# A change to a kernel

A Trainium2 kernel in raw Bass. Each change is traced through the code before it is run; then its result is given, and at the end why.

## The inputs

From the reference program:

~~~python
kernel_name = 'mk_adj_resnorm_d4_adj_r2_d38b7b'
~~~

The reference program's inputs, by name, type and shape:

~~~text
x: float32 [4096, 128]
adj: float32 [4096, 4096]
L0_gnn_W1: float32 [128, 128]
L0_gnn_b1: float32 [128]
L0_gnn_W2: float32 [128, 128]
L0_gnn_b2: float32 [128]
L1_gnn_Wq: float32 [128, 128]
L1_gnn_bq: float32 [128]
L1_gnn_Wk: float32 [128, 128]
L1_gnn_bk: float32 [128]
L1_gnn_Wv: float32 [128, 128]
L1_gnn_bv: float32 [128]
L1_gnn_Ws: float32 [128, 128]
L1_gnn_bs: float32 [128]
L1_gnn_Wb: float32 [384, 1]
L2_gnn_W: float32 [128, 128]
L2_gnn_b: float32 [128]
L3_gnn_d_list: float32 [3, 4096]
L3_gnn_weight: float32 [128, 128]
L3_gnn_filt: float32 [3, 4096]
L3_gnn_bias: float32 [128]
~~~

## The kernel

This version passes the check below. Parts that the changes do not touch are left out, as marked.

~~~python
from contextlib import ExitStack
import concourse.bass as bass
from concourse import mybir
from concourse.alu_op_type import AluOpType as ALU
ds = bass.ds
N, F, P = 4096, 128, 128
NB = N // P
CH = 512
BPC = CH // P
NCH = N // CH
TQ = 4
TC = NB // TQ
K_NEAR = 4
HEADS, C = 4, 32
JD = 3
LN_EPS = 1e-5
SPLIT = 64.0
MASKED = -1e30
# ... lines 19 to 28 stand in the diff
        self.eng, self.sem, self.base, self.turn, self.n = eng, sem, 0, None, 0
    def link(self, ins):
        self.n += 1
        ins.then_inc(self.sem, 1)
        self.eng.wait_ge(self.sem, self.value())
    def value(self):
        if self.turn is None:
            return self.base + self.n
        i, first, per_turn = self.turn
        return i * per_turn + (self.base + self.n - first * per_turn)
    def enter(self, i, first, per_turn):
        self.base, self.n, self.turn = self.base + self.n, 0, (i, first, per_turn)
# ... lines 41 to 44 left out
def graph_layers_kernel(nc, x, adj, W1, b1, W2, b2, Wq, bq, Wk, bk, Wv, bv, Ws, bs, Wb, Wh, bh,
# ... lines 46 to 48 left out
    X_AX = mybir.AxisListType.X
# ... lines 50 to 52 left out
    with ctx:
        def sb(name, shape, dt=f32):
            return ctx.enter_context(nc.sbuf_tensor(name, shape, dt))
        def sem(name):
            return ctx.enter_context(nc.semaphore(name))
        RES = TQ - 1
        xres = sb("xres", [P, NB * F])
# ... lines 60 to 62 left out
        adj_rows = sb("adj_rows", [P, N])
        maskb = sb("maskb", [P, 2, N], bf16)
        yT_sb = sb("yT_sb", [P, 2, CH])
        ident = sb("ident", [P, P])
# ... lines 67 to 69 left out
        wq4 = sb("wq4", [P, HEADS, 4, C])
        wk4 = sb("wk4", [P, HEADS, 4, C])
        bq4 = sb("bq4", [P, HEADS])
        bk4 = sb("bk4", [P, HEADS])
        bias_sb = sb("bias_sb", [P, 6, F])
        wb_sb = sb("wb_sb", [P, 3 * F])
# ... lines 76 to 105 left out
        gat = adj_rows[:, 0:2 * K_NEAR * F].rearrange("p (s n f) -> p s n f", s=2, n=K_NEAR)
        near_u = adj_rows[:, 2 * CH:4 * CH].rearrange("p (b f) -> p b f", f=F)
        e_tx = sb("e_tx", [P, 2 * CH])
        e_t, e_exp = e_tx[:, 0:CH], e_tx[:, CH:2 * CH]
        e_cq = sb("e_cq", [P, 2 * CH])
        e_c, e_q = e_cq[:, 0:CH], e_cq[:, CH:2 * CH]
# ... lines 112 to 114 left out
        oc = sb("oc", [P, 2, CH])
        xst = sb("xst", [P, 2, F])
        xTst = sb("xTst", [P, 2, P])
# ... lines 118 to 125 stand in the diff
        den4 = sb("den4", [P, HEADS])
        rden4 = sb("rden4", [P, HEADS])
        oTs = sb("oTs", [P, HEADS, P])
        cat = e_tx[:, 0:6 * F].rearrange("p (s n) -> p s n", s=2)
        cat_t = oc[:, 0, 0:3 * F]
        gate_z = sb("gate_z", [P, 1])
        gate_e = sb("gate_e", [P, 1])
        gate_b = sb("gate_b", [P, 1])
        att = sb("att", [P, F])
        xr_new = oc[:, 1, 0:F]
        o_sum = oc[:, 1, F:2 * F]
        st6 = sb("st6", [P, 6])
        mv = sb("mv", [P, 2])
        a_std = sb("a_std", [P, 1])
        a_rstd = sb("a_rstd", [P, 1])
        PS = ctx.enter_context(nc.psum_tensor("PS", [P, 8 * CH], f32))
        def bank(b):
            return PS[:, b * CH:(b + 1) * CH]
# ... lines 144 to 152 left out
        kst = R2[:, :].bitcast(f16).rearrange("p (h n) -> p h n", h=HEADS)
        key_rows = [tiles[:, 2, :], tiles[:, 3, :]]
        att_w = [tiles[:, h, :] for h in range(HEADS)]
        V = XA
        W_1, W_2, W_H, W_F, W_Q, W_K, W_V, W_S = (w_sb[:, i, :] for i in range(8))
        B_1, B_2, B_H, B_F, B_V, B_S = (bias_sb[:, i, :] for i in range(6))
# ... lines 159 to 164 left out
        def over_features(vec, n=BPC, f=F):
            return vec.unsqueeze(2).to_broadcast([P, n, f])
# ... lines 167 to 216 left out
        k_stacked = sem("k_stacked")
        mask_rows_in = sem("mask_rows_in")
        mask_ready = sem("mask_ready")
# ... lines 220 to 226 stand in the diff
        q_stacked = sem("q_stacked")
        s_ready = sem("s_ready")
        s_taken = sem("s_taken")
        max_ready = sem("max_ready")
        exp_done = sem("exp_done")
        pt_ready = sem("pt_ready")
        pt_by_act = sem("pt_by_act")
        pt_by_dve = sem("pt_by_dve")
        o_ready = sem("o_ready")
        o_copied = sem("o_copied")
        o_turned = sem("o_turned")
        gate_in = sem("gate_in")
        gate_exp = sem("gate_exp")
        avar_ready = sem("avar_ready")
        astd_ready = sem("astd_ready")
        att_done = sem("att_done")
        passed = sem("passed")
        act_link = sem("act_link")
# ... lines 245 to 264 left out
        def apart(eng):
            eng.sem_inc(passed, 1)
        block = ctx.enter_context(nc.Block())
        @block.sync
        def _(sp):
# ... lines 270 to 272 left out
            def load_rows(j, q):
                src = adj[ds(j * CH, CH), q * TC * P:(q + 1) * TC * P]
# ... lines 275 to 288 left out
            def load_tile(j, q):
                sp.dma_start(tiles16[:, q, :, :, :].rearrange("p a c n -> p (a c n)"),
                             adjT[ds((j * TQ + q) * P, P), :]).then_inc(tile_in[q], 16)
            def slot_free(k, j, q):
                if q < RES:
                    sp.wait_ge(tile_used[q], j + (loads_before(k, q) - (1 if is_kept(k, q) else 0)))
                else:
                    sp.wait_ge(y_ready, j + NCH * k)
# ... lines 297 to 302 left out
            sp.wait_ge(bank_turned, (NCH * TQ - 1) * TC)
            sp.wait_ge(rows_summed, NCH * TQ - 1)
            sp.wait_ge(adjT_out[0], 16)
            load_tile(0, 0)
            sp.wait_ge(bank_turned, NCH * TQ * TC)
            sp.wait_ge(rows_summed, NCH * TQ)
            sp.wait_ge(adjT_out[1], 16)
            load_tile(0, 1)
            for i in range(2):
                sp.wait_ge(adjT_out[i], 16 * NCH * TQ // 2)
                load_tile(0, 2 + i)
            load_rest(K_AGG1)
            for q in range(TQ):
                slot_free(K_AGG2, 0, q)
                if q >= 2:
                    sp.wait_ge(near_found, NB)
                load_tile(0, q)
            load_rest(K_AGG2)
            def load_mask_rows(b):
                sp.dma_start(adj_rows[:, :], adj[ds(b * P, P), :]).then_inc(mask_rows_in, 16)
            sp.wait_ge(att_done, 1)
            load_mask_rows(0)
            with sp.Fori(1, NB) as b:
                sp.wait_ge(mask_ready, b)
                apart(sp)
                load_mask_rows(b)
            def keep_tile(q):
                sp.dma_start(kept[q].rearrange("p a c n -> p (a c n)"), adjT[q * P:(q + 1) * P, :])\
# ... lines 331 to 337 stand in the diff
            for k in (K_HOP1, K_HOP2, K_FRM1, K_FRM2):
                slot_free(k, 0, RES)
                load_tile(0, RES)
                load_rest(k)
            for s in range(2):
                sp.wait_ge(out_stored[s], 16 * NCH // 2)
        @block.gpsimd
        def _(pool):
            pool.memset(ident[:, :], 0.0).then_inc(made, 1)
            pool.wait_ge(made, 1)
            pool.affine_select(out=ident[:, :], in_=ident[:, :], compare_op=ALU.not_equal, fill=1.0,
                               base=0, pattern=[[-1, P]], channel_multiplier=1).then_inc(made, 1)
            fills = [(eps_ln, LN_EPS), (zero1, 0.0), (neg_half, -0.5 * SPLIT ** 2), (ones3, 1.0)]
            fills += [(lo_q[C * r:C * (r + 1)], -1.0 if r >= 2 else 0.0) for r in range(4)]
            fills += [(lo_k[C * r:C * (r + 1)], -1.0 if r % 2 else 0.0) for r in range(4)]
# ... lines 353 to 356 left out
            def gather(b, s):
# ... lines 358 to 360 left out
                apart(pool)
# ... lines 362 to 371 left out
                    pool.wait_ge(u_ready, b - 1)
                    pool.wait_ge(rows_gathered[s], i * (16 * K_NEAR))
                    gather(b, s)
# ... lines 375 to 386 stand in the diff
            pe.wait_ge(fs_summed, 1)
            pe.transpose(PS[:, 0:NB], frm_t[:, 0, :], ident[0:NB, 0:NB]).then_inc(fs_turned, 1)
            pe.wait_ge(deg_ready, 1)
            def turn_tile(j, q, first):
                pe.wait_ge(rows_in[q % 2], j * 32 + 16 * (q // 2 + 1))
                for c in range(TC):
                    if not first:
                        pe.wait_ge(bank_split, j * (TQ * TC) + ((q - 1) * TC + c + 1))
                    for b in range(BPC):
                        src = tiles[:, q % 2, (b * TC + c) * P:(b * TC + c + 1) * P]
                        ins = pe.transpose(PS[:, c * CH + b * P:c * CH + (b + 1) * P], src, ident[:, :])
                    ins.then_inc(bank_turned, 1)
            def turn_chunk(j, first):
                for q in range(TQ):
                    turn_tile(j, q, first and q == 0)
# ... lines 402 to 405 left out
            def product(k):
                X = operand_of[k]
                first_c = NCH * k
                def quarter(j, s, q, head):
# ... lines 410 to 418 left out
                    for c in range(TC):
# ... lines 420 to 424 left out
                        ins = pe.matmul(bank(s), x_lo, t_hi, start=False,
                                        stop=(m == NB - 1 and k != K_AGG2), skip_group_check=True)
                    if q == RES:
                        if k != K_AGG2:
                            ins.then_inc(y_ready, 1)
# ... lines 430 to 480 left out
            def keys(b, first):
                z_hi, z_lo = (part[:, ds(b * P, P)] for part in zT)
                for g in range(NG):
                    if not first:
                        pe.wait_ge(keys_copied, b * NG + (g + 1 - NG))
                    for h in range(GRP // CH):
# ... lines 487 to 491 left out
                        ins = pe.matmul(PS[:, o:o + CH], ones3[:, :], sq3[:, o:o + CH], start=False,
                                        stop=True)
                    ins.then_inc(keys_ready, 1)
# ... lines 495 to 497 left out
            pe.wait_ge(keys_copied, NB * NG)
            product(K_AGG2)
            def kv_chunk(j, s, first):
                pe.wait_ge(kx_staged, j + 1)
                for b in range(BPC):
                    ins = pe.transpose(bank(4 + s)[:, b * P:(b + 1) * P], oc[:, s, b * P:(b + 1) * P],
                                       ident[:, :])
                ins.then_inc(kx_turned, 1)
# ... lines 506 to 508 left out
                for b in range(BPC):
                    ins = pe.matmul(bank(6 + s)[:, b * P:(b + 1) * P], yT_sb[:, s, b * P:(b + 1) * P],
                                    W_V, start=True, stop=True)
                ins.then_inc(v_ready, 1)
                for h in range(HEADS):
                    if not (first and s == 0):
                        pe.wait_ge(k_halved, j * HEADS + (h + 1 - HEADS))
                    pe.matmul(bank(h), wk4[:, h, :, :].rearrange("p r c -> p (r c)"), yT_sb[:, s, :],
                              start=True, stop=True).then_inc(k_ready, 1)
            pe.wait_ge(att_done, 1)
            kv_chunk(0, 0, True)
            kv_chunk(1, 1, True)
            with pe.Fori(1, NCH // 2) as i:
                kv_chunk(i * 2, 0, False)
# ... lines 523 to 615 stand in the diff
            with pe.Fori(1, NB // 2 - 1) as i:
                for s in range(2):
                    for h in range(HEADS):
                        phase(i * 2 + s, s, h, True, True, True)
# ... lines 620 to 626 stand in the diff
        @block.scalar
        def _(act):
            chain = Count(act, act_link)
            act.wait_ge(made, N_MADE)
            def store_tile(t, q):
                act.wait_ge(bank_split, t * TC + TC)
                act.dma_start(adjT[ds(t * P, P), :],
                              tiles16[:, 2 + q % 2, :, :, :].rearrange("p a c n -> p (a c n)"))\
                    .then_inc(adjT_out[q % 2], 16)
            def copy_tile(j, q, first, fresh):
                if not fresh:
                    act.wait_ge(adjT_out[q % 2], j * 32 + 16 * (q // 2))
                for c in range(TC):
                    act.wait_ge(bank_turned, j * (TQ * TC) + (q * TC + c + 1))
                    act.activation(tiles16[:, 2 + q % 2, 0, c, :], bank(c), ACT.Copy, scale=SPLIT)\
# ... lines 642 to 651 left out
            act.activation(deg[:, :], rowsum[:, :], ACT.Sqrt, bias=zero1[:, :]).then_inc(deg_root, 1)
            def product(k):
                first_c = NCH * k
                def chunk(j, s, n_ln, n_sw):
# ... lines 656 to 658 left out
                    if k == K_AGG1:
# ... lines 660 to 665 left out
                        act.sem_inc(zT_ready, 1)
# ... lines 667 to 670 left out
                    if k in (K_AGG2, K_HOP2, K_FRM2):
                        act.wait_ge(var_ready, j + (n_ln + 1))
                        act.activation(e_std[:, :], e_var[:, :], ACT.Sqrt, scale=1.0 / F,
                                       bias=eps_ln[:, :]).then_inc(std_ready, 1)
# ... lines 675 to 684 left out
            def keys(b, s, first):
                if not first:
                    act.wait_ge(near_found, b - 1)
                for g in range(NG):
                    act.wait_ge(keys_ready, b * NG + (g + 1))
                    act.activation(key_rows[s][:, g * GRP:(g + 1) * GRP], PS[:, g * GRP:(g + 1) * GRP],
                                   ACT.Copy).then_inc(keys_copied, 1)
# ... lines 692 to 699 left out
            act.activation(near_t[:, :], near_s[:, :], ACT.Sqrt, bias=zero1[:, :]).then_inc(s_near, 1)
# ... lines 701 to 704 left out
            act.activation(deg[:, :], rdeg2[:, :], ACT.Sqrt, bias=zero1[:, :]).then_inc(deg2_root, 1)
# ... lines 706 to 709 left out
            def kv_chunk(j, s, first):
                act.wait_ge(kx_turned, j + 1)
                if not first:
                    act.wait_ge(k_ready, j * HEADS - HEADS)
                act.activation(yT_sb[:, s, :], bank(4 + s), ACT.Copy).then_inc(kx_copied, 1)
                for h in range(HEADS):
                    r = h % 2
# ... lines 717 to 723 stand in the diff
                                   scale=SPLIT)\
                        .then_inc(k_halved, 1)
            khi = maskb[:, 0, 0:2 * CH].bitcast(f16).rearrange("p (r n) -> p r n", r=2)
            kv_chunk(0, 0, True)
            kv_chunk(1, 1, True)
# ... lines 729 to 744 stand in the diff
                    ins = act.activation(q_hi[:, hh, :], src, ACT.Identity, bias=bq4[:, h:h + 1],
                                   scale=SPLIT)
                ins.then_inc(q_halved, 1)
            def exponentials(v, s, h, i):
                if i == 0:
                    act.wait_ge(max_ready, v + 1)
                w = att_w[h][:, i * EXP:(i + 1) * EXP]
                act.activation(w, w, ACT.Exp, bias=nbias[:, h:h + 1], scale=ATT_SCALE / SPLIT ** 2,
# ... lines 753 to 762 stand in the diff
                act.activation(gate_e[:, :], gate_z[:, :], ACT.Exp, scale=-1.0, bias=zero1[:, :])\
                    .then_inc(gate_exp, 1)
            def root(b):
                act.wait_ge(avar_ready, b + 1)
                act.activation(a_std[:, :], mv[:, 1:2], ACT.Sqrt, bias=eps_ln[:, :]).then_inc(astd_ready, 1)
# ... lines 768 to 793 stand in the diff
                for h in range(HEADS):
                    phase(s, s, h, s > 0, True)
            with act.Fori(1, NB // 2 - 1) as i:
                for s in range(2):
                    for h in range(HEADS):
                        phase(i * 2 + s, s, h, True, True)
# ... lines 800 to 806 stand in the diff
                product(k)
        @block.vector
        def _(dve):
            chain = Count(dve, dve_link)
            link = chain.link
            dve.wait_ge(consts_in, N_CONSTS)
            dve.wait_ge(made, N_MADE)
            link(dve.tensor_tensor(frm_t[:, :, :], frm[:, 0, :, :], frm[:, 1, :, :], ALU.mult))
            link(dve.tensor_tensor(frm_t[:, :, :], frm_t[:, :, :], frm[:, 0, :, :], ALU.mult))
            link(dve.tensor_tensor(frm_t[:, 0, :], frm_t[:, 0, :], frm_t[:, 1, :], ALU.add))
            dve.tensor_tensor(frm_t[:, 0, :], frm_t[:, 0, :], frm_t[:, 2, :], ALU.add).then_inc(fs_summed, 1)
            for h in range(HEADS):
                for w4, w in ((wq4, W_Q), (wk4, W_K)):
                    link(dve.tensor_copy(w4[:, h, :, :], w[:, C * h:C * (h + 1)].unsqueeze(1)
# ... lines 821 to 824 left out
            dve.tensor_copy(fscale[:, :], PS[:, 0:NB]).then_inc(deg_ready, 1)
# ... lines 826 to 831 left out
            def sum_rows(j, q):
                dve.wait_ge(rows_in[q % 2], j * 32 + 16 * (q // 2 + 1))
                dve.tensor_reduce(rs_part[:, q, ds(j * BPC, BPC)],
                                  tiles[:, q % 2, :].rearrange("p (b m) -> p b m", b=BPC),
                                  X_AX, ALU.add).then_inc(rows_summed, 1)
# ... lines 837 to 845 left out
            def split(k, j, src):
                hi, lo = (part[:, ds(j * CH, CH)] for part in operand_of[k])
                link(dve.tensor_scalar(hi, src, SPLIT, None, ALU.mult))
                dve.scalar_tensor_tensor(lo, src, SPLIT, hi, ALU.mult, ALU.subtract).then_inc(x_ready[k], 1)
# ... lines 850 to 974 left out
            def search(b, s):
                dve.wait_ge(keys_copied, b * NG + NG)
# ... lines 977 to 991 left out
            dve.tensor_scalar(near_s[:, :], near_s[:, :], 0.0, 1e-10, ALU.max, ALU.add).then_inc(d_near, 1)
            dve.wait_ge(s_near, 2)
            link(dve.tensor_reduce(rdeg2[:, :], ns, X_AX, ALU.add))
            dve.tensor_tensor(rdeg2[:, :], rdeg2[:, :], rowsum[:, :], ALU.add).then_inc(deg2_ready, 1)
            link(dve.tensor_scalar(near_s[:, :], near_s[:, :], SPLIT ** 2, None, ALU.mult))
            dve.wait_ge(deg2_root, 1)
            link(dve.reciprocal(rdeg2[:, :], deg[:, :]))
            scale_x(K_AGG2, rdeg2)
            product(K_AGG2)
            khi = maskb[:, 0, 0:2 * CH].bitcast(f16).rearrange("p (r n) -> p r n", r=2)
            def stage_chunk(j, s):
                dve.tensor_copy(oc[:, s, :], xres[:, ds(j * CH, CH)]).then_inc(kx_staged, 1)
            def kv_chunk(j, s, nxt):
                if nxt:
# ... lines 1006 to 1008 left out
                dve.tensor_tensor(by_block(V[:, ds(j * CH, CH)]), by_block(bank(6 + s)), over_blocks(B_V),
                                  ALU.add).then_inc(v_taken, 1)
# ... lines 1011 to 1017 stand in the diff
                kv_chunk(i * 2, 0, True)
                kv_chunk(i * 2 + 1, 1, True)
# ... lines 1020 to 1039 stand in the diff
            def stack_queries(b, s, pr):
# ... lines 1041 to 1129 stand in the diff
            chain.leave(NB // 2 - 2)
# ... lines 1131 to 1139 stand in the diff
            for k in (K_HOP1, K_HOP2, K_FRM1, K_FRM2):
                product(k)
_INS = ['x', 'adj', 'L0_gnn_W1', 'L0_gnn_b1', 'L0_gnn_W2', 'L0_gnn_b2', 'L1_gnn_Wq', 'L1_gnn_bq',
# ... lines 1143 to 1163 left out
~~~

## The check

Each version is built for the chip and then run in the instruction-level simulator with its race detector on. The run must end, and the outputs must be finite and agree with the reference within bounds. A version can fail by a data race, a semaphore race, a deadlock, NaN or inf, wrong values, a read of memory that it has not written, or a refusal by the build. The simulator fills memory that was never written with NaN and refuses most reads of bytes that still belong to an earlier tile. The race detector takes semaphore waits and drains, with what follows from them, as order. Queue order serves between TensorE's matmuls and transposes, except in the row-tile case below; on another engine it does not order a compute instruction's write after an earlier compute instruction's read, whatever the distance. It also counts as data races, when nothing orders them, two engines on one PSUM bank and 32-partition quadrant, reads included; two matmuls from different row tiles of one tiling mode into one bank and quadrant; and two Pool instructions in which different Q7 cores both read or both write the same 16 partitions, the cores being counted from each operand's start partition. A wait on an engine's compute instruction covers its earlier compute instructions. Most reads of SBUF or PSUM bytes last written under another tensor's name are refused, padding included.

## Change 1, to the kernel above

~~~diff
--- before.py
+++ after.py
@@ -19,10 +19,13 @@
 ATT_SCALE = 1.0 / float(C) ** 0.5
 GRP = 1024
 NG = N // GRP
-EXP = 2048
+EXP = 1024
 STEPS = NB // 4
-ACT_STEPS = [0, 1, 3, 4, 6, 7]
-DVE_STEPS = [t for t in range(STEPS) if t not in ACT_STEPS]
+DVE_STEPS = [1, 4, 6]
+ACT_STEPS = [t for t in range(STEPS) if t not in DVE_STEPS]
+S_RING = 2
+T_RING = 4
+LAG = 3
 K_AGG1, K_AGG2, K_HOP1, K_HOP2, K_FRM1, K_FRM2 = range(6)
 class Count:
     def __init__(self, eng, sem):
@@ -118,8 +121,8 @@
         q_full = sb("q_full", [P, 2, P])
         q_hi = sb("q_hi", [P, 2, P], f16)
         qst = sb("qst", [P, 2, HEADS, P], f16)
-        pts = e_cq[:, :].rearrange("p (s n) -> p s n", s=2)
-        mx_part = sb("mx_part", [P, NG])
+        pts = [e_c, e_q, yT_sb[:, 0, :], yT_sb[:, 1, :]]
+        mx_part = sb("mx_part", [P, STEPS])
         mx4 = sb("mx4", [P, 2, HEADS])
         nbias = sb("nbias", [P, HEADS])
         den = sb("den", [P, 2, HEADS, N // EXP])
@@ -220,7 +223,6 @@
         xst_ready = sem("xst_ready")
         xT_turned = sem("xT_turned")
         xT_copied = sem("xT_copied")
-        xr_ready = sem("xr_ready")
         xr_taken = sem("xr_taken")
         q_ready = sem("q_ready")
         q_halved = sem("q_halved")
@@ -331,7 +333,7 @@
                     .then_inc(kept_in[q], 16)
             sp.wait_ge(mask_ready, NB)
             keep_tile(0)
-            sp.wait_ge(s_ready, NB * HEADS * NG)
+            sp.wait_ge(s_ready, NB * HEADS * STEPS)
             keep_tile(1)
             keep_tile(2)
             sp.wait_ge(pt_ready, NB * HEADS * STEPS)
@@ -375,12 +377,21 @@
             pool.wait_ge(k_stacked, NCH * HEADS)
             def stage_x(b, s):
                 pool.tensor_copy(xst[:, s, :], xres[:, ds(b * F, F)]).then_inc(xst_ready, 1)
-            stage_x(0, 0)
-            stage_x(1, 1)
+            def mask(b, s):
+                pool.wait_ge(mask_rows_in, b * 16 + 16)
+                apart(pool)
+                pool.tensor_scalar(maskb[:, s, :], adj_rows[:, :], 0.0, MASKED, ALU.is_equal, ALU.mult)\
+                    .then_inc(mask_ready, 1)
+            for s in range(2):
+                stage_x(s, s)
+            mask(1, 1)
             with pool.Fori(1, NB // 2) as i:
                 for s in range(2):
-                    pool.wait_ge(xT_turned, i * 2 + (s - 1))
-                    stage_x(i * 2 + s, s)
+                    b = i * 2 + s
+                    pool.wait_ge(xT_turned, b - 1)
+                    stage_x(b, s)
+                    pool.wait_ge(s_taken, (b - 1) * (HEADS * STEPS))
+                    mask(b, s)
         @block.tensor
         def _(pe):
             pe.wait_ge(made, N_MADE)
@@ -523,93 +534,91 @@
                 kv_chunk(i * 2 + 1, 1, False)
             pe.wait_ge(k_stacked, NCH * HEADS)
             pe.wait_ge(v_taken, NCH)
-            OUT = 6 * CH
-            MISC = 7 * CH
-            def turn_x(b, s, prev):
+            def turn_x(b, s, m):
                 pe.wait_ge(xst_ready, b + 1)
-                if prev:
-                    pe.wait_ge(gate_in, b - 2)
-                pe.transpose(PS[:, MISC:MISC + P], xst[:, s, :], ident[:, :]).then_inc(xT_turned, 1)
-            def queries(b, s, pr):
+                pe.transpose(bank(m)[:, 0:P], xst[:, s, :], ident[:, :]).then_inc(xT_turned, 1)
+            def queries(b, s, pr, m):
                 if pr == 0:
                     pe.wait_ge(xT_copied, b + 1)
-                    pe.matmul(PS[:, MISC:MISC + F], xTst[:, s, :], W_S, start=True,
-                              stop=True).then_inc(xr_ready, 1)
+                    pe.matmul(bank(m)[:, 0:F], xTst[:, s, :], W_S, start=True, stop=True)
                 else:
-                    pe.wait_ge(xr_taken, b + 1)
+                    pe.wait_ge(q_halved, b * 2 + 1)
                 for hh in range(2):
-                    o = MISC + P + hh * P
-                    ins = pe.matmul(PS[:, o:o + P], wq4[:, 2 * pr + hh, :, :].rearrange("p r c -> p (r c)"),
+                    o = P + hh * P
+                    ins = pe.matmul(bank(m)[:, o:o + P],
+                                    wq4[:, 2 * pr + hh, :, :].rearrange("p r c -> p (r c)"),
                                     xTst[:, s, :], start=True, stop=True)
                 ins.then_inc(q_ready, 1)
-            def scores(v, qb, s, h, i, first):
-                if i == 0 and h % 2 == 0:
+            def scores(v, qb, s, h, t, first):
+                if t == 0 and h % 2 == 0:
                     pe.wait_ge(q_stacked, qb * 2 + (h // 2 + 1))
-                if not (first and i < 2):
-                    pe.wait_ge(s_taken, v * NG + (i - 1))
-                for n in range(GRP // CH):
-                    o = i * GRP + n * CH
-                    p_o = (i % 2) * GRP + n * CH
-                    ins = pe.matmul(PS[:, p_o:p_o + CH], qst[:, s, h, :], kst[:, h, o:o + CH],
-                                    start=True, stop=True)
-                ins.then_inc(s_ready, 1)
+                if not (first and t < S_RING):
+                    pe.wait_ge(s_taken, v * STEPS + (t - S_RING + 1))
+                pe.matmul(bank(t % S_RING), qst[:, s, h, :], kst[:, h, t * CH:(t + 1) * CH],
+                          start=True, stop=True).then_inc(s_ready, 1)
             def turn_weights(v, h, t):
-                if t % (STEPS * EXP // N) == 0:
-                    pe.wait_ge(exp_done, v * (N // EXP) + (t * 4 * P // EXP + 1))
+                if t % (EXP // CH) == 0:
+                    pe.wait_ge(exp_done, v * (N // EXP) + (t // (EXP // CH) + 1))
                 for r in range(4):
                     col = (4 * t + r) * P
-                    o = (4 + t % 2) * CH + r * P
-                    ins = pe.transpose(PS[:, o:o + P], att_w[h][:, col:col + P], ident[:, :])
+                    ins = pe.transpose(bank(S_RING + t % T_RING)[:, r * P:(r + 1) * P],
+                                       att_w[h][:, col:col + P], ident[:, :])
                 ins.then_inc(pt_ready, 1)
-            def weigh_values(b, v, h, t, prev):
+            def weigh_values(b, s, v, h, t, prev, prevprev):
                 if t in ACT_STEPS:
                     pe.wait_ge(pt_by_act, v * len(ACT_STEPS) + (ACT_STEPS.index(t) + 1))
                 else:
                     pe.wait_ge(pt_by_dve, v * len(DVE_STEPS) + (DVE_STEPS.index(t) + 1))
                 if t == 0 and h == 0 and prev:
-                    pe.wait_ge(o_copied, b)
+                    if prevprev:
+                        pe.wait_ge(gate_in, b - 1)
+                    else:
+                        pe.wait_ge(q_halved, 4)
                 for r in range(4):
                     m = 4 * t + r
-                    ins = pe.matmul(PS[C * r:C * (r + 1), OUT + h * P:OUT + (h + 1) * P],
+                    ins = pe.matmul(bank(6 + s)[C * r:C * (r + 1), h * P:(h + 1) * P],
                                     V[:, m * F + C * h:m * F + C * (h + 1)],
-                                    pts[:, t % 2, r * P:(r + 1) * P], start=(t == 0),
+                                    pts[t % T_RING][:, r * P:(r + 1) * P], start=(t == 0),
                                     stop=(t == STEPS - 1), skip_group_check=True,
                                     tile_position=(0, C * r))
                 if t == STEPS - 1 and h == HEADS - 1:
                     ins.then_inc(o_ready, 1)
-            def turn_out(b, s, asked):
+            def turn_out(b, m, asked):
                 pe.wait_ge(o_copied, b + 1)
                 if asked:
                     pe.wait_ge(q_halved, b * 2 + 6)
                 for h in range(HEADS):
-                    ins = pe.transpose(PS[:, MISC + h * P:MISC + (h + 1) * P], oTs[:, h, :], ident[:, :])
+                    ins = pe.transpose(bank(m)[:, h * P:(h + 1) * P], oTs[:, h, :], ident[:, :])
                 ins.then_inc(o_turned, 1)
             def phase(b, s, h, prev, prevprev, nxt):
                 v = b * HEADS + h
                 for t in range(STEPS):
+                    if t >= LAG:
+                        weigh_values(b, s, v, h, t - LAG, prev, prevprev)
+                    elif h > 0:
+                        weigh_values(b, s, v - 1, h - 1, STEPS + t - LAG, prev, prevprev)
+                    elif prev:
+                        weigh_values(b - 1, 1 - s, v - 1, HEADS - 1, STEPS + t - LAG, True, True)
                     turn_weights(v, h, t)
-                    if t > 0:
-                        weigh_values(b, v, h, t - 1, prev)
-                    if t % 2 == 0 and (h < 2 or nxt):
+                    if h < 2 or nxt:
                         scores(v + 2, b if h < 2 else b + 1, s if h < 2 else 1 - s, (h + 2) % HEADS,
-                               t // 2, False)
-                    if h == 0 and nxt:
-                        if t == 0:
-                            turn_x(b + 1, 1 - s, prevprev)
-                        if t == 4:
-                            queries(b + 1, 1 - s, 0)
-                    if h == 1:
-                        if t == 0 and nxt:
-                            queries(b + 1, 1 - s, 1)
-                        if t == 5 and prev:
-                            turn_out(b - 1, 1 - s, nxt)
-                weigh_values(b, v, h, STEPS - 1, prev)
-            turn_x(0, 0, False)
-            queries(0, 0, 0)
-            queries(0, 0, 1)
+                               t, False)
+                    if nxt and h == 0 and t == 5:
+                        if prev:
+                            pe.wait_ge(o_copied, b)
+                        else:
+                            pe.wait_ge(q_halved, 2)
+                        turn_x(b + 1, 1 - s, 7 - s)
+                    if nxt and h == 1 and t % 4 == 0:
+                        queries(b + 1, 1 - s, t // 4, 7 - s)
+                    if prev and h == 2 and t == 0:
+                        turn_out(b - 1, 7 - s, nxt)
+            turn_x(0, 0, 7)
+            queries(0, 0, 0, 7)
+            queries(0, 0, 1, 7)
             for v in range(2):
-                for i in range(NG):
-                    scores(v, 0, 0, v, i, v == 0)
+                for t in range(STEPS):
+                    scores(v, 0, 0, v, t, v == 0)
             for s in range(2):
                 for h in range(HEADS):
                     phase(s, s, h, s > 0, False, True)
@@ -620,7 +629,9 @@
             for s in range(2):
                 for h in range(HEADS):
                     phase(NB - 2 + s, s, h, True, True, s == 0)
-            turn_out(NB - 1, 1, False)
+            for t in range(STEPS - LAG, STEPS):
+                weigh_values(NB - 1, 1, NB * HEADS - 1, HEADS - 1, t, True, True)
+            turn_out(NB - 1, 7, False)
             pe.wait_ge(att_done, NB + 1)
             for k in (K_HOP1, K_HOP2, K_FRM1, K_FRM2):
                 product(k)
@@ -717,7 +728,7 @@
                     act.wait_ge(k_ready, j * HEADS + (h + 1))
                     if not (first and s == 0 and h < 2):
                         act.wait_ge(k_stacked, j * HEADS + (h - 1))
-                    act.activation(pts[:, r, :], bank(h), ACT.Identity, bias=bk4[:, h:h + 1],
+                    act.activation(pts[r], bank(h), ACT.Identity, bias=bk4[:, h:h + 1],
                                    scale=SPLIT)\
                         .then_inc(act_link, 1)
                     act.activation(khi[:, r, :], bank(h), ACT.Identity, bias=bk4[:, h:h + 1],
@@ -729,16 +740,18 @@
             with act.Fori(1, NCH // 2) as i:
                 kv_chunk(i * 2, 0, False)
                 kv_chunk(i * 2 + 1, 1, False)
-            def copy_xT(b, s):
+            def copy_xT(b, s, m):
                 act.wait_ge(xT_turned, b + 1)
-                act.activation(xTst[:, s, :], PS[:, 7 * CH:7 * CH + P], ACT.Copy).then_inc(xT_copied, 1)
-            def halve_queries(b, s, pr, first):
+                act.activation(xTst[:, s, :], bank(m)[:, 0:P], ACT.Copy).then_inc(xT_copied, 1)
+            def halve_queries(b, s, pr, m, first):
                 act.wait_ge(q_ready, b * 2 + (pr + 1))
+                if pr == 0:
+                    act.wait_ge(xr_taken, b + 1)
                 if not (first and pr == 0):
                     act.wait_ge(q_stacked, b * 2 + pr)
                 for hh in range(2):
                     h = 2 * pr + hh
-                    src = PS[:, 7 * CH + P + hh * P:7 * CH + P + (hh + 1) * P]
+                    src = bank(m)[:, P + hh * P:P + (hh + 1) * P]
                     act.activation(q_full[:, hh, :], src, ACT.Identity, bias=bq4[:, h:h + 1],
                                    scale=SPLIT)\
                         .then_inc(act_link, 1)
@@ -753,10 +766,10 @@
                                accum_out=den[:, s, h, i:i + 1]).then_inc(exp_done, 1)
             def copy_turned(v, t):
                 act.wait_ge(pt_ready, v * STEPS + (t + 1))
-                act.activation(pts[:, t % 2, :], bank(4 + t % 2), ACT.Copy).then_inc(pt_by_act, 1)
-            def copy_out(b, s):
+                act.activation(pts[t % T_RING], bank(S_RING + t % T_RING), ACT.Copy).then_inc(pt_by_act, 1)
+            def copy_out(b, m):
                 act.wait_ge(o_ready, b + 1)
-                act.activation(oTs[:, :, :].rearrange("p r n -> p (r n)"), bank(6), ACT.Copy)\
+                act.activation(oTs[:, :, :].rearrange("p r n -> p (r n)"), bank(m), ACT.Copy)\
                     .then_inc(o_copied, 1)
             def gate(b):
                 act.wait_ge(gate_in, b + 1)
@@ -768,26 +781,23 @@
             def phase(b, s, h, prev, nxt):
                 v = b * HEADS + h
                 for t in range(STEPS):
+                    if prev and h == 0 and t == LAG:
+                        copy_out(b - 1, 7 - s)
                     if t in ACT_STEPS:
                         copy_turned(v, t)
-                    if h == 0:
-                        if t == 0 and prev:
-                            copy_out(b - 1, 1 - s)
-                        if t == 1 and nxt:
-                            copy_xT(b + 1, 1 - s)
-                        if t == 6 and nxt:
-                            halve_queries(b + 1, 1 - s, 0, False)
-                    if h == 1 and t == 1 and nxt:
-                        halve_queries(b + 1, 1 - s, 1, False)
-                    if h == 2 and t == 4 and prev:
+                    if nxt and h == 0 and t == 6:
+                        copy_xT(b + 1, 1 - s, 7 - s)
+                    if nxt and h == 1 and t % 4 == 2:
+                        halve_queries(b + 1, 1 - s, t // 4, 7 - s, False)
+                    if prev and h == 3 and t == 0:
                         gate(b - 1)
-                    if h == 3 and t == 4 and prev:
+                    if prev and h == 3 and t == 6:
                         root(b - 1)
-                    if t in (1, 4) and (h < HEADS - 1 or nxt):
-                        exponentials(v + 1, s if h < HEADS - 1 else 1 - s, (h + 1) % HEADS, t // 4)
-            copy_xT(0, 0)
-            halve_queries(0, 0, 0, True)
-            halve_queries(0, 0, 1, True)
+                    if t % 2 == 1 and (h < HEADS - 1 or nxt):
+                        exponentials(v + 1, s if h < HEADS - 1 else 1 - s, (h + 1) % HEADS, t // 2)
+            copy_xT(0, 0, 7)
+            halve_queries(0, 0, 0, 7, True)
+            halve_queries(0, 0, 1, 7, True)
             for i in range(N // EXP):
                 exponentials(0, 0, 0, i)
             for s in range(2):
@@ -800,7 +810,7 @@
             for s in range(2):
                 for h in range(HEADS):
                     phase(NB - 2 + s, s, h, True, s == 0)
-            copy_out(NB - 1, 1)
+            copy_out(NB - 1, 7)
             gate(NB - 1)
             root(NB - 1)
             for k in (K_HOP1, K_HOP2, K_FRM1, K_FRM2):
@@ -1011,7 +1021,7 @@
                 for h in range(HEADS):
                     dve.wait_ge(k_halved, j * HEADS + (h + 1))
                     dve.scalar_tensor_tensor(kst[:, h, ds(j * CH, CH)], khi[:, h % 2, :], lo_k[:, :],
-                                             pts[:, h % 2, :], ALU.mult, ALU.add).then_inc(k_stacked, 1)
+                                             pts[h % 2], ALU.mult, ALU.add).then_inc(k_stacked, 1)
             stage_chunk(0, 0)
             stage_chunk(1, 1)
             with dve.Fori(0, NCH // 2 - 1) as i:
@@ -1020,20 +1030,15 @@
             kv_chunk(NCH - 2, 0, False)
             kv_chunk(NCH - 1, 1, False)
             dve.wait_ge(k_stacked, NCH * HEADS)
-            def mask(b, s):
-                dve.wait_ge(mask_rows_in, b * 16 + 16)
-                dve.tensor_scalar(maskb[:, s, :], adj_rows[:, :], 0.0, MASKED, ALU.is_equal, ALU.mult)\
-                    .then_inc(mask_ready, 1)
-            def take_scores(v, s, h, i):
-                dve.wait_ge(s_ready, v * NG + (i + 1))
+            def take_scores(v, s, h, t):
+                dve.wait_ge(s_ready, v * STEPS + (t + 1))
                 apart(dve)
-                o = (i % 2) * GRP
                 dve.tensor_tensor_reduce(
-                    out=att_w[h][:, i * GRP:(i + 1) * GRP], in0=PS[:, o:o + GRP],
-                    in1=maskb[:, s, i * GRP:(i + 1) * GRP], scale=1.0, scalar=-3.0e38, op0=ALU.add,
-                    op1=ALU.max, accum_out=mx_part[:, i:i + 1]).then_inc(s_taken, 1)
-                if i == NG - 1:
-                    dve.wait_ge(s_taken, v * NG + (i + 1))
+                    out=att_w[h][:, t * CH:(t + 1) * CH], in0=bank(t % S_RING),
+                    in1=maskb[:, s, t * CH:(t + 1) * CH], scale=1.0, scalar=-3.0e38, op0=ALU.add,
+                    op1=ALU.max, accum_out=mx_part[:, t:t + 1]).then_inc(s_taken, 1)
+                if t == STEPS - 1:
+                    dve.wait_ge(s_taken, v * STEPS + (t + 1))
                     link(dve.tensor_reduce(mx4[:, s, h:h + 1], mx_part[:, :], X_AX, ALU.max))
                     dve.tensor_scalar(nbias[:, h:h + 1], mx4[:, s, h:h + 1], -ATT_SCALE / SPLIT ** 2, None,
                                       ALU.mult).then_inc(max_ready, 1)
@@ -1041,89 +1046,108 @@
                 dve.wait_ge(q_halved, b * 2 + (pr + 1))
                 dve.scalar_tensor_tensor(qst[:, s, 2 * pr:2 * pr + 2, :], q_hi[:, :, :], lo_q[:, :],
                                          q_full[:, :, :], ALU.mult, ALU.add).then_inc(q_stacked, 1)
-            def take_xr(b, s):
-                dve.wait_ge(xr_ready, b + 1)
-                dve.tensor_tensor(xr_new[:, :], PS[:, 7 * CH:7 * CH + F], B_S, ALU.add)\
-                    .then_inc(xr_taken, 1)
+            def take_xr(b, m):
+                dve.wait_ge(q_ready, b * 2 + 1)
+                dve.tensor_tensor(xr_new[:, :], bank(m)[:, 0:F], B_S, ALU.add).then_inc(xr_taken, 1)
             def keep_xr(b, s):
                 dve.wait_ge(xr_taken, b + 1)
                 link(dve.tensor_copy(cat[:, s, F:2 * F], xr_new[:, :]))
             def copy_turned(v, t):
                 dve.wait_ge(pt_ready, v * STEPS + (t + 1))
-                dve.tensor_copy(pts[:, t % 2, :], bank(4 + t % 2)).then_inc(pt_by_dve, 1)
-            def normalise(b, s):
-                dve.wait_ge(o_turned, b + 1)
-                link(dve.tensor_reduce(den4[:, :], den[:, s, :, :], X_AX, ALU.add))
-                link(dve.reciprocal(rden4[:, :], den4[:, :]))
-                link(dve.scalar_tensor_tensor(rden4[:, :], mx4[:, s, :], MASKED / 10, rden4[:, :],
-                                              ALU.is_gt, ALU.mult))
-                link(dve.tensor_reduce(o_sum[:, :].rearrange("p (h c) -> p h c", h=HEADS),
-                                       bank(7).rearrange("p (h r c) -> p h c r", h=HEADS, r=4),
-                                       X_AX, ALU.add))
-                link(dve.tensor_tensor(cat[:, s, 0:F].rearrange("p (c h) -> p h c", h=HEADS),
-                                       o_sum[:, :].rearrange("p (h c) -> p h c", h=HEADS),
-                                       over_features(rden4[:, :], HEADS, C), ALU.mult))
-                link(dve.tensor_tensor(cat[:, s, 2 * F:3 * F], cat[:, s, 0:F], cat[:, s, F:2 * F],
-                                       ALU.subtract))
-                link(dve.tensor_tensor_reduce(out=cat_t[:, :], in0=cat[:, s, :], in1=wb_sb[:, :], scale=1.0,
-                                              scalar=0.0, op0=ALU.mult, op1=ALU.add,
-                                              accum_out=gate_z[:, :]))
-                dve.sem_inc(gate_in, 1)
-            def blend(b, s):
-                dve.wait_ge(gate_exp, b + 1)
-                link(dve.tensor_scalar(gate_b[:, :], gate_e[:, :], 1.0, None, ALU.add))
-                link(dve.reciprocal(gate_b[:, :], gate_b[:, :]))
-                link(dve.tensor_scalar(gate_b[:, :], gate_b[:, :], -1.0, None, ALU.mult))
-                link(dve.scalar_tensor_tensor(att[:, :], cat[:, s, 2 * F:3 * F], gate_b[:, :],
-                                              cat[:, s, 0:F], ALU.mult, ALU.add))
-                link(dve.tensor_tensor(att[:, :], att[:, :], xres[:, ds(b * F, F)], ALU.add))
-                link(dve.bn_stats(st6[:, :], att[:, :]))
-                apart(dve)
-                link(dve.bn_aggr(mv[:, :], st6[:, :]))
-                dve.sem_inc(avar_ready, 1)
-            def finish(b, s):
-                dve.wait_ge(astd_ready, b + 1)
-                link(dve.reciprocal(a_rstd[:, :], a_std[:, :]))
-                dve.tensor_scalar(xres[:, ds(b * F, F)], att[:, :], mv[:, 0:1], a_rstd[:, :], ALU.subtract,
-                                  ALU.mult).then_inc(att_done, 1)
+                dve.tensor_copy(pts[t % T_RING], bank(S_RING + t % T_RING)).then_inc(pt_by_dve, 1)
+            def weigh_heads(b, s, part):
+                if part == 0:
+                    dve.wait_ge(exp_done, b * (HEADS * N // EXP) + (HEADS * N // EXP))
+                    link(dve.tensor_reduce(den4[:, :], den[:, s, :, :], X_AX, ALU.add))
+                elif part == 1:
+                    link(dve.reciprocal(rden4[:, :], den4[:, :]))
+                else:
+                    link(dve.scalar_tensor_tensor(rden4[:, :], mx4[:, s, :], MASKED / 10, rden4[:, :],
+                                                  ALU.is_gt, ALU.mult))
+            def normalise(b, s, m, part):
+                if part == 0:
+                    dve.wait_ge(o_turned, b + 1)
+                    link(dve.tensor_reduce(o_sum[:, :].rearrange("p (h c) -> p h c", h=HEADS),
+                                           bank(m).rearrange("p (h r c) -> p h c r", h=HEADS, r=4),
+                                           X_AX, ALU.add))
+                elif part == 1:
+                    link(dve.tensor_tensor(cat[:, s, 0:F].rearrange("p (c h) -> p h c", h=HEADS),
+                                           o_sum[:, :].rearrange("p (h c) -> p h c", h=HEADS),
+                                           over_features(rden4[:, :], HEADS, C), ALU.mult))
+                elif part == 2:
+                    link(dve.tensor_tensor(cat[:, s, 2 * F:3 * F], cat[:, s, 0:F], cat[:, s, F:2 * F],
+                                           ALU.subtract))
+                else:
+                    link(dve.tensor_tensor_reduce(out=cat_t[:, :], in0=cat[:, s, :], in1=wb_sb[:, :],
+                                                  scale=1.0, scalar=0.0, op0=ALU.mult, op1=ALU.add,
+                                                  accum_out=gate_z[:, :]))
+                    dve.sem_inc(gate_in, 1)
+            def blend(b, s, part):
+                if part == 0:
+                    dve.wait_ge(gate_exp, b + 1)
+                    link(dve.tensor_scalar(gate_b[:, :], gate_e[:, :], -1.0, -1.0, ALU.mult, ALU.add))
+                elif part == 1:
+                    link(dve.reciprocal(gate_b[:, :], gate_b[:, :]))
+                elif part == 2:
+                    link(dve.scalar_tensor_tensor(att[:, :], cat[:, s, 2 * F:3 * F], gate_b[:, :],
+                                                  cat[:, s, 0:F], ALU.mult, ALU.add))
+                elif part == 3:
+                    link(dve.tensor_tensor(att[:, :], att[:, :], xres[:, ds(b * F, F)], ALU.add))
+                elif part == 4:
+                    link(dve.bn_stats(st6[:, :], att[:, :]))
+                else:
+                    apart(dve)
+                    link(dve.bn_aggr(mv[:, :], st6[:, :]))
+                    dve.sem_inc(avar_ready, 1)
+            def finish(b, part):
+                if part == 0:
+                    dve.wait_ge(astd_ready, b + 1)
+                    link(dve.reciprocal(a_rstd[:, :], a_std[:, :]))
+                else:
+                    dve.tensor_scalar(xres[:, ds(b * F, F)], att[:, :], mv[:, 0:1], a_rstd[:, :],
+                                      ALU.subtract, ALU.mult).then_inc(att_done, 1)
             def phase(b, s, h, prev, nxt):
                 v = b * HEADS + h
                 for t in range(STEPS):
-                    if t % 2 == 0 and (h < 2 or nxt):
+                    if t in DVE_STEPS:
+                        copy_turned(v, t)
+                    if h < 2 or nxt:
                         if h == 2 and t == 0:
                             dve.wait_ge(mask_ready, b + 2)
-                        take_scores(v + 2, s if h < 2 else 1 - s, (h + 2) % HEADS, t // 2)
-                    if t in DVE_STEPS:
-                        copy_turned(v, t)
-                    if h == 1 and t == 3 and nxt:
-                        stack_queries(b + 1, 1 - s, 1)
-                if h == 0 and nxt:
-                    stack_queries(b + 1, 1 - s, 0)
-                    take_xr(b + 1, 1 - s)
-                    mask(b + 1, 1 - s)
-                if h == 1:
-                    if prev:
-                        normalise(b - 1, 1 - s)
-                    if nxt:
+                        take_scores(v + 2, s if h < 2 else 1 - s, (h + 2) % HEADS, t)
+                    if h == 0 and prev and t < 3:
+                        weigh_heads(b - 1, 1 - s, t)
+                    if h == 1 and nxt:
+                        if t == 1:
+                            take_xr(b + 1, 7 - s)
+                        if t in (4, 7):
+                            stack_queries(b + 1, 1 - s, t // 5)
+                    if h == 2 and prev and 2 <= t < 6:
+                        normalise(b - 1, 1 - s, 7 - s, t - 2)
+                    if h == 3 and prev:
+                        if 1 <= t < 7:
+                            blend(b - 1, 1 - s, t - 1)
+                    if h == 3 and nxt and t == 6:
                         keep_xr(b + 1, 1 - s)
-                if h == 2 and prev:
-                    blend(b - 1, 1 - s)
-                if h == 3 and prev:
-                    finish(b - 1, 1 - s)
-            mask(0, 0)
+                    if h == 3 and prev and t == 7:
+                        finish(b - 1, 0)
+                        finish(b - 1, 1)
+            dve.wait_ge(mask_rows_in, 16)
+            dve.tensor_scalar(maskb[:, 0, :], adj_rows[:, :], 0.0, MASKED, ALU.is_equal, ALU.mult)\
+                .then_inc(mask_ready, 1)
+            take_xr(0, 7)
             stack_queries(0, 0, 0)
-            take_xr(0, 0)
             stack_queries(0, 0, 1)
             keep_xr(0, 0)
             dve.wait_ge(mask_ready, 1)
             for v in range(2):
-                for i in range(NG):
-                    take_scores(v, 0, v, i)
+                for t in range(STEPS):
+                    take_scores(v, 0, v, t)
             for s in range(2):
                 for h in range(HEADS):
                     phase(s, s, h, s > 0, True)
             with dve.Fori(1, NB // 2 - 1) as i:
-                chain.enter(i, 1, 2 * (4 + 7 + 7 + 1 + 1))
+                chain.enter(i, 1, 2 * (4 + 3 + 4 + 6 + 1 + 1))
                 for s in range(2):
                     for h in range(HEADS):
                         phase(i * 2 + s, s, h, True, True)
@@ -1131,9 +1155,14 @@
             for s in range(2):
                 for h in range(HEADS):
                     phase(NB - 2 + s, s, h, True, s == 0)
-            normalise(NB - 1, 1)
-            blend(NB - 1, 1)
-            finish(NB - 1, 1)
+            for part in range(3):
+                weigh_heads(NB - 1, 1, part)
+            for part in range(4):
+                normalise(NB - 1, 1, 7, part)
+            for part in range(6):
+                blend(NB - 1, 1, part)
+            for part in range(2):
+                finish(NB - 1, part)
             dve.wait_ge(att_done, NB + 1)
             for j in range(NCH):
                 split(K_HOP1, j, xres[:, j * CH:(j + 1) * CH])
~~~

### Trace

1. Hunks in order.
- Constants: EXP 1024, DVE_STEPS [1,4,6], ACT_STEPS [0,2,3,5,7], S_RING 2, T_RING 4, LAG 3. STEPS = 8.
- `pts` becomes four buffers: e_c, e_q, yT_sb[:,0], yT_sb[:,1]; `mx_part` is [P,8]; `den` is [P,2,4,4].
- `xr_ready` removed.
- SP: the `s_ready` final count becomes NB·HEADS·STEPS.
- Pool: takes over `mask` for b ≥ 1 (reads adj_rows, writes maskb, increments mask_ready).
- PE: scores in banks 0-1, transposes in banks 2-5, output in bank 6+s, miscellany in bank 7-s; `weigh_values` lags by 3.
- ACT: `pts[r]`, bank arguments, `halve_queries` waits xr_taken, new schedule.
- DVE: `pts[h % 2]`, `take_scores` per chunk, `take_xr` waits q_ready, epilogue split into parts, mask 0 inline, per_turn changed.

2. Pool `mask(1, 1)`. It waits `mask_rows_in` ≥ 32. SP issues `load_mask_rows(1)` after `sp.wait_ge(mask_ready, 1)`, which DVE's mask 0 gives. DVE's mask 0 follows `dve.wait_ge(k_stacked, NCH * HEADS)`, so the `khi` alias in maskb[:,0] is finished. Increments of mask_ready come from two engines, but each load waits on the previous mask, so value b+1 can only be met by mask b. Operands are SBUF only, legal for GpSimd.

3. Pool loop, overwrite of maskb[:,s]. Mask b replaces mask b-2, read by `take_scores` of heads 4(b-2) to 4(b-2)+3. The wait is `s_taken` ≥ (b-1)·32; b=2 gives 32, all of block 0. b=31 gives 960, all of block 29. DVE waits `mask_ready` ≥ b+2 at phase (b, h=2, t=0), by which point it has issued every take_scores of block b. Mask b+1 needs only block b-1, so no cycle forms. Neighbours on Pool: `stage_x` and `mask` share no bytes, and all operands start at partition 0. Do consecutive masks both reading adj_rows conflict? Mask b follows mask b-1 through SP's wait and the DMA.

4. Score ring. `pe.wait_ge(s_taken, v * STEPS + (t - S_RING + 1))`: global index g = 8v+t waits for g-1 takes, which includes g-2, the last reader of bank t%2. For v=1, t=0, first is False, and the wait is 7. The total of s_ready is 128·8 = 1024, matching SP.

5. Transpose ring, bank 2+t%4. `turn_weights` at global step g overwrites the bank copied at g-4. PE ran `weigh_values(g-4)` at step g-1, waiting on pt_by_act or pt_by_dve for that copy. The copy into pts[t%4] at g waits `pt_ready` ≥ g+1; the matmuls of g-4 that read this buffer precede that transpose on the PE queue, and a wait on it covers earlier PE instructions. For the first four steps, banks 2-5 and yT_sb were last used in `kv_chunk`. PE waits k_stacked = 32, which follows k_halved, k_ready and kx_copied. yT_sb is written under its own name.

6. `exp_done` counts. Four per head; PE waits 4v + t//2 + 1 at even t, covering columns 1024·(t//2) onward. ACT issues `exponentials(v+1, i=t//2)` at t = 1,3,5,7. att_w[(h+2)%4] rewritten by take_scores(v+2) was transposed in phase v-2, and s_ready follows that on PE.

7. Bank 7-s, b=0, s=0. Prologue: turn_x into bank 7, copy_xT, queries 0 after xT_copied, `take_xr` after q_ready = 1, halve 0 after xr_taken = 1, queries 1 after q_halved = 1. DVE and ACT are serialised on the bank. In phase (0,0,0,t=5), turn_x(1) waits q_halved ≥ 2. Block 0's output in bank 6 starts at (h=0, t=3); its previous reader is covered by `v_taken`.

8. Block 1, output in bank 7. At (1,h=0,t=3), prev without prevprev, PE waits q_halved ≥ 4, the last ACT read for block 1's queries. Miscellany for block 2 goes to bank 6: turn_x(2) waits `o_copied` ≥ 1; ACT's copy_out(0, 6) at t=3 waits o_ready = 1, given at PE (1,0,t=2). turn_out(0, 6) at (1,2,0) waits q_halved ≥ 6, the second halve of block 2. Block 2's output into bank 6 waits `gate_in` ≥ 1, given after normalise(0) read the bank. In general gate_in ≥ b-1 is normalise(b-2), which read bank 6+s.

9. Accumulation bits. In bank 6+s, `start=(t == 0)` of head h+1 is issued at step t=3, after head h's steps 5,6,7 at t=0,1,2. The Trainium skill, "PSUM — Partial Sum Buffer", says a first matmul clears the bits of the bank and quadrant but leaves the data; head h is complete by then, so its sums stand.

10. Deadlock around queries, phase (b, h=1). PE t=0 queries 0; DVE t=1 take_xr; ACT t=2 halve 0; PE t=4 waits q_halved; DVE t=4 stack 0 (4//5 = 0); ACT t=6 halve 1 needs q_ready and q_stacked ≥ 2b'+1; DVE t=7 stack 1 (7//5 = 1). ACT's halve at t=2 needs DVE past copy_turned(1) and take_scores(1), which need PE step 1, which needs only copies lagged by 3. ACT's halve at t=6 needs DVE at t=4, needing PE step 4, needing halve 0. PE (h=2,t=0) needs q_stacked 0 and q_halved 1; ACT reaches t=6 after copy 5. Every wait points to an earlier step.

11. `den[:, s']` read in `weigh_heads(b-1)` part 0 at DVE (b,0,0), after exp_done ≥ 16b. The next writer is exponentials of block b+1 head 0 at ACT (b,3,1), after max_ready from DVE (b,2,7), which is later than the linked read. mx4[:, 1-s] is read at (b,0,2), linked, and rewritten at (b,2,7). nbias[h] is rewritten after s_ready of v+4, which follows PE's exp_done waits for head v.

12. `cat[:, 1-s, F:2F]`: keep_xr(b+1) at (b,3,6) follows normalise(b-1) part 3 at (b,2,5), linked; blend reads only 0:F and 2F:3F. xr_new is rewritten at (b+1,1,1) after the linked keep_xr. `att` and `mv`: blend(b) follows finish(b-1) part 1, which increments att_done without a link. Is the write ordered after that read? Later DVE instructions are linked and waited on, and a wait covers earlier ones on the engine. oTs: copy_out(b) waits o_ready, later on PE than turn_out(b-1).

13. Link count per block: four max reductions, 3 + 4 + 6, keep_xr 1, finish 1, total 19; `2 * (4 + 3 + 4 + 6 + 1 + 1)` = 38 matches. The gate: 1/(-e-1) equals the old -1/(1+e). `act_link` increments in kv and halve are unchanged.

14. Cross waits late in a block. DVE (b,3,1) waits gate_exp from ACT (b,3,0), which needs gate_in from DVE (b,2,5). DVE (b,3,7) waits astd_ready from root at ACT t=6, needing avar_ready from DVE t=6; ACT's copy at t=5 needs PE step 5, needing s_taken of t=2 and copies up to t=2. Tail: weigh 5-7, o_ready = 32, copy_out(31,7), turn_out waits o_copied = 32, normalise waits o_turned = 32. In block 31, turn_out(30, 6) waits o_copied = 31 and reuses bank 6 safely. xst[:,s] reads of xres precede finish(b) through xst_ready, PE and o_turned.

15. No fault was found in the printed lines. The riskiest new accesses are the shared use of banks 6 and 7, closed by `pe.wait_ge(gate_in, b - 1)` and `pe.wait_ge(o_copied, b)`, and Pool's write of maskb, closed by `pool.wait_ge(s_taken, (b - 1) * (HEADS * STEPS))`. The version is expected to pass; a data race through a left-out line is the remaining risk.

Verdict before the run: it passes the check (chance of passing: 72 in 100).

### Result

The version passed the check.

## Why change 1 passed

A near version failed with a data race:

~~~text
PsumBankConflict: PSUM bank conflict (core 0): Activation READ(PS) and the earlier DVE READ(PS) both use PSUM bank 7, partitions 0-31, and nothing orders them: the earlier instruction is DVE instruction #915 and engine Activation is only synchronized with DVE instructions through #909.
Prior Instruction I-9497 : DVE TensorTensor wait:S[xr_ready]>=2 out=[dt.float32@oc_set+512:[[1024, 128], [1, 128]]] in=[dt.float32@PS_set+3584:[[4096, 128], [1, 128]], dt.float32@bias_sb_set+640:[[768, 128], [1, 128]]] op=AluOpType.add  update:S[xr_taken]++1
[cut]
~~~

From that version to this one:

~~~diff
--- before.py
+++ after.py
@@ -224,5 +224,4 @@
         xT_turned = sem("xT_turned")
         xT_copied = sem("xT_copied")
-        xr_ready = sem("xr_ready")
         xr_taken = sem("xr_taken")
         q_ready = sem("q_ready")
@@ -381,4 +380,5 @@
             def mask(b, s):
                 pool.wait_ge(mask_rows_in, b * 16 + 16)
+                apart(pool)
                 pool.tensor_scalar(maskb[:, s, :], adj_rows[:, :], 0.0, MASKED, ALU.is_equal, ALU.mult)\
                     .then_inc(mask_ready, 1)
@@ -541,8 +541,6 @@
                 if pr == 0:
                     pe.wait_ge(xT_copied, b + 1)
-                    pe.matmul(bank(m)[:, 0:F], xTst[:, s, :], W_S, start=True,
-                              stop=True).then_inc(xr_ready, 1)
+                    pe.matmul(bank(m)[:, 0:F], xTst[:, s, :], W_S, start=True, stop=True)
                 else:
-                    pe.wait_ge(xr_taken, b + 1)
                     pe.wait_ge(q_halved, b * 2 + 1)
                 for hh in range(2):
@@ -610,5 +608,4 @@
                             pe.wait_ge(o_copied, b)
                         else:
-                            pe.wait_ge(xr_taken, 1)
                             pe.wait_ge(q_halved, 2)
                         turn_x(b + 1, 1 - s, 7 - s)
@@ -749,4 +746,6 @@
             def halve_queries(b, s, pr, m, first):
                 act.wait_ge(q_ready, b * 2 + (pr + 1))
+                if pr == 0:
+                    act.wait_ge(xr_taken, b + 1)
                 if not (first and pr == 0):
                     act.wait_ge(q_stacked, b * 2 + pr)
@@ -1049,5 +1048,5 @@
                                          q_full[:, :, :], ALU.mult, ALU.add).then_inc(q_stacked, 1)
             def take_xr(b, m):
-                dve.wait_ge(xr_ready, b + 1)
+                dve.wait_ge(q_ready, b * 2 + 1)
                 dve.tensor_tensor(xr_new[:, :], bank(m)[:, 0:F], B_S, ALU.add).then_inc(xr_taken, 1)
             def keep_xr(b, s):
@@ -1137,6 +1136,6 @@
             dve.tensor_scalar(maskb[:, 0, :], adj_rows[:, :], 0.0, MASKED, ALU.is_equal, ALU.mult)\
                 .then_inc(mask_ready, 1)
+            take_xr(0, 7)
             stack_queries(0, 0, 0)
-            take_xr(0, 7)
             stack_queries(0, 0, 1)
             keep_xr(0, 0)
~~~

The weakest place is bank 7-s while it holds a block's `W_S` product and its queries. DVE's `take_xr` reads `bank(m)[:, 0:F]`; ACT's `halve_queries` reads columns from `P` on. The rule comes from the check and from the Trainium skill, "PSUM — Partial Sum Buffer": two engines on one bank and quadrant collide, even two reads of disjoint columns. Message and skill agree.

In the starting kernel `take_xr` followed `stack_queries(b + 1, 1 - s, 0)`, which waits `q_halved`, and PE waited `xr_taken` before the second query pair. The new loop runs `take_xr` at t == 1, before that stack at t = 4, so the order now comes from `act.wait_ge(xr_taken, b + 1)` at `pr == 0`.

The near version lacked that wait. I-9497 is `take_xr` for block 1: `xr_ready>=2`, `PS_set+3584` = 7·512. The ACT reader is likely block 1's first `halve_queries`. Block 0 escaped because that prologue stacked first.

The passing version also waits `dve.wait_ge(q_ready, b * 2 + 1)`, which puts the read after the first pair of query matmuls into that bank, and moves `take_xr(0, 7)` ahead of `stack_queries(0, 0, 0)`, which would otherwise wait in a cycle; neither is run alone. The chip: not run.

The trace in hindsight. Step 7 decided it: "halve 0 after xr_taken = 1", so DVE and ACT are serialised on bank 7. It ran this for block 0 only; the near version's conflict is in block 1, where the same wait asks for 2.

Step 10 is false in "needs only copies lagged by 3": PE step 1 also waits in `scores` for `s_taken` ≥ (v+2)·8, a DVE take from the previous phase, so no cycle follows.

Step 15 ranked `gate_in` and `o_copied` first and did not name `xr_taken`. The pass settles step 15's doubt for the simulator.

To carry over. When a schedule change moves a DVE or ACT read of a PSUM bank that holds several results, list every engine that touches that bank and quadrant, reads of disjoint columns included. Find the wait that orders each pair, in the loop as well as in the prologue.
